# A change to a kernel

A Trainium2 kernel in Tile for eight cores. Each change is traced through the code before it is run; then its result is given, and at the end why.

## The inputs

From the reference program:

~~~python
kernel_name = 'mk_adaln_d1_jaxref_r8_d39bb7'
~~~

The reference program's inputs, by name, type and shape, before any split over the cores:

~~~text
L0_attn_x: bfloat16 [4, 1024, 128]
L0_attn_w_qkv: bfloat16 [384, 128]
L0_attn_w_proj: bfloat16 [128, 128]
L0_attn_b_proj: bfloat16 [128]
L0_ffn_g1: bfloat16 [128]
L0_ffn_g2: bfloat16 [128]
L0_ffn_wq: bfloat16 [128, 1024]
L0_ffn_wk: bfloat16 [128, 256]
L0_ffn_wv: bfloat16 [128, 256]
L0_ffn_wo: bfloat16 [1024, 128]
L0_ffn_router_w: bfloat16 [128, 8]
L0_ffn_router_b: bfloat16 [8]
L0_ffn_w1: bfloat16 [8, 128, 256]
L0_ffn_w2: bfloat16 [8, 128, 256]
L0_ffn_w3: bfloat16 [8, 256, 128]
L0_c: bfloat16 [4, 128]
L0_wmod: bfloat16 [128, 768]
~~~

## The kernel

This version passes the check below. Parts that the changes do not touch are left out, as marked.

~~~python
import numpy as np
import concourse.bass as bass
from concourse import mybir
from concourse.libnrt import (
    PhysicalAddress,
    get_dma_mask_from_physical,
    logical_to_physical_core_id,
)
DT = mybir.dt
F32, F32R, F16, BF16, U32 = DT.float32, DT.float32r, DT.float16, DT.bfloat16, DT.uint32
ACT = mybir.ActivationFunctionType
ALU = mybir.AluOpType
AX = mybir.AxisListType
ET = mybir.EngineType
CHIP = [list(range(8))]
SHIFT = 15.0
GROUPS = [[0], [1, 7], [2, 6], [3, 5], [4]]
def input_shard_spec():
    return {
        "L0_attn_x": (("core_a", "core_b"), None, None),
        "L0_c": (("core_a", "core_b"), None),
    }
def _tables():
# ... lines 24 to 37 left out
    for p in range(2):
        q = 8 * a + 4 * p + jj
        for slot in range(2):
            pp = p if slot == 0 else 1 - p
            k = 8 * a + 4 * pp + jj
            hid = np.where(k[None, :] <= q[:, None], 0.0, -60000.0)
            for half in range(2):
                mask[p, 64 * half : 64 * half + 64, 64 * slot : 64 * slot + 64] = hid
    import ml_dtypes
    lower = np.triu(np.ones((128, 128), np.float32), 1)
# ... lines 48 to 63 left out
    t32[:, 128:144] = np.tile(np.arange(8), 2)[None]
# ... lines 65 to 68 left out
def kernel(tc, ins, outs):
# ... lines 70 to 75 left out
    with ExitStack() as es:
        sb = es.enter_context(tc.tile_pool(name="sb", bufs=1))
        ps = es.enter_context(tc.tile_pool(name="ps", bufs=1, space=bass.MemoryType.PSUM))
        wk_pool = es.enter_context(tc.tile_pool(name="wk", bufs=2))
        def S(shape, dt, name, **kw):
            return sb.tile(shape, dt, name=name, **{"tag": name, **kw})
        def W(shape, dt, tag, bufs=2):
            return wk_pool.tile(shape, dt, name=tag, tag=tag, bufs=bufs)
        turn = [0]
        def P1(name, tag=None):
            if tag is None:
                turn[0] += 1
                tag = "op"[turn[0] % 2]
            return ps.tile([128, 512], F32, name=name, tag=tag, bufs=2)
        def P2(name):
            return ps.tile([128, 2, 512], F32, name=name, tag="S", bufs=2)
        V, G, A, T = nc.vector, nc.gpsimd, nc.scalar, nc.tensor
        mm = T.matmul
        PE_, AC_, DV_, PO_ = ET.PE, ET.Activation, ET.DVE, ET.Pool
# ... lines 95 to 128 left out
        dma(out=rope[:], in_=rope_d[:, :, :, :][bass.ds(par, 1)].rearrange("o q s u -> q (o s) u"))
        t16 = S([128, 1216], F16, "t16")
        dma(out=t16[:], in_=t16_d[:, :, :][bass.ds(pid, 1)].rearrange("o q u -> q (o u)"))
        maskt = t16[:, 0:128]
# ... lines 133 to 149 left out
        iota0 = t32[:, 128:144]
        iota1 = t32[:, 144:160]
        identb = S([128, 128], BF16, "identb")
        ones16 = S([128, 128], F16, "ones16")
        onesb = S([128, 128], BF16, "onesb")
        mhalf = S([128, 8], F32, "mhalf")
        warm = S([128, 1], F32, "warm")
        warmp = S([128, 1], F32, "warmp")
        onep = S([128, 1], F32, "onep")
        V.memset(onep[:], 1.0)
        shiftb = S([128, 1], F32, "shiftb")
        id2 = S([128, 64], F16, "id2")
        wqs = S([128, 1024], BF16, "wqs")
        wks = S([128, 256], BF16, "wks")
        G.memset(mhalf[:], -0.5)
        G.tensor_tensor(warmp[:], onep[:], mhalf[:, 0:1], op=ALU.pow)
        G.memset(onesb[:], 1.0)
        G.memset(wo[0:127, :, 128:129], 0.0)
        idle = S([128, 512], BF16, "idle")
        V.memset(idle[:], 0.0)
        def keep_warm(n, tag=None):
            p = P2("pidle")[:, 0, :] if tag == "S" else P1("pidle", tag)[:]
            for _ in range(n):
                mm(p, lhsT=idle[:, 0:128], rhs=idle[:], start=True, stop=True)
# ... lines 174 to 177 left out
        ce = S([128, 1], F32, "ce")
        half = {}
        def x_tile(eng, t):
            return xb16[t // 2 % 2][:, bass.ds((half[eng] if t < 4 else 2 - half[eng]) + t % 2, 1), :].rearrange("q o e -> q (o e)")
        def row(r):
            return r.rearrange("q (o e) -> q o e", o=1).to_broadcast([128, 4, 128])
# ... lines 184 to 188 left out
        def bn(t):
            V.bn_stats(st1[:, t, :], x_tile(V, t))
        def aggr(a):
            for t in range(a, a + 2):
                V.bn_aggr(mv1[:, t, :], st1[:, t, :])
        def ln_rstd(a):
            V.tensor_scalar(mv1[:, a : a + 2, 1], mv1[:, a : a + 2, 1], 1e-5, None, ALU.add)
            G.tensor_tensor(rs1[:, a : a + 2], mv1[:, a : a + 2, 1], mhalf[:, 0:2], op=ALU.pow)
        def ln_shift(a):
            V.scalar_tensor_tensor(nb1[:, a : a + 2], mv1[:, a : a + 2, 0], -1.0, rs1[:, a : a + 2], ALU.mult, ALU.mult)
        def ln_apply(t, act):
            if act:
                A.activation(xn[:, t, :], x_tile(A, t), ACT.Identity, bias=nb1[:, t : t + 1], scale=rs1[:, t : t + 1])
            else:
                V.tensor_scalar(xn[:, t, :], x_tile(V, t), mv1[:, t, 0:1], rs1[:, t : t + 1], ALU.subtract, ALU.mult)
# ... lines 204 to 206 left out
        D1 = S([128, 1], F32, "D1")
        sa16 = S([128, 1], F16, "sa16")
        Ah = S([128, 128], F16, "Ah")
        Al = S([128, 128], F16, "Al")
        sc1 = float(1.0 / np.sqrt(np.float32(8.0)))
        wT = S([128, 2, 128], BF16, "wT")
        avec = S([128, 2], F32, "avec")
        xTh = S([128, 1024], F16, "xTh")
        xTl = S([128, 1024], F16, "xTl")
        Qh = S([128, 512], F16, "Qh")
        Ql = S([128, 512], F16, "Ql")
        slb = S([128, 2, 128], BF16, "slb")
        own = slice(0, 512)
        def pxt_mm(pt, t):
            T.transpose(pt[:, 128 * (t % 4) : 128 * (t % 4) + 128], xn[:, t, :], identf)
        def xt_hi(pt, hf):
            A.activation(xTh[:, 512 * hf : 512 * hf + 512], pt[:], ACT.Copy, scale=D1[:])
        def xt_lo(pt, hf):
            cs = slice(512 * hf, 512 * hf + 512)
            V.scalar_tensor_tensor(xTl[:, cs], pt[:], D1[:], xTh[:, cs], ALU.mult, ALU.subtract)
        bound = S([128, 64], F32, "bound")
        rwf = S([128, 8], F32, "rwf")
# ... lines 229 to 232 left out
        def front():
            half[V] = V.partition_id() % 2 * 2
            A.activation(ce[:], cT[:], ACT.Exp, scale=-1.0)
            half[A] = A.partition_id() % 2 * 2
            bn(0)
            bn(1)
# ... lines 239 to 242 left out
            V.reciprocal(ce[:], ce[:])
            A.activation(cf[:], cT[:], ACT.Copy, scale=ce[:])
            A.activation(sl[:, 0:1], cT[:], ACT.Copy, scale=ce[:])
            A.activation(sl[:, 1:2], sl[:, 0:1], ACT.Identity, scale=-1.0, bias=cf[:])
            keep_warm(3, "p")
            pA = P1("pA", "o")
# ... lines 249 to 264 left out
            ln_apply(1, True)
            A.activation(Ah[:], pA[:, 0:128], ACT.Copy, scale=sc1)
            ln_apply(2, True)
            aggr(6)
# ... lines 269 to 304 left out
            xt_lo(pt1, 1)
            A.activation(Qh[:], pq, ACT.Identity, bias=avec[:, 0:1])
            pT = ps.tile([128, 2, 128], BF16, name="pT", tag="p", bufs=2)
            T.transpose(pT[:, 0, :], wqkv[:, 2, :], identb[:])
            T.transpose(pT[:, 1, :], wp[:], identb[:])
            V.scalar_tensor_tensor(Ql[:], pq, avec[:, 0:1], Qh[:], ALU.add, ALU.subtract)
            A.copy(wT[:], pT[:])
            G.tensor_scalar(gcol[:], gc16[:], float(np.sqrt(128.0)), None, ALU.mult)
            for hf in range(2):
                r = slice(64 * hf, 64 * hf + 64)
# ... lines 315 to 326 left out
        rb = S([128, 128], F32, "rb")
        wpg = S([128, 2, 128], F16, "wpg")
        wpgf = S([128, 128], F32, "wpgf")
        xbase = S([128, 4, 128], F32, "xbase")
        def modulate_mm():
            pmb = P1("pmb", "o")
            for k in range(2):
                mm(pmb[:], lhsT=slb[:, k, :], rhs=wmod[:, 256:768], start=(k == 0), stop=(k == 1))
            A.copy(mods[:], pmb[:].rearrange("q (i e) -> q i e", i=4))
        def modulate1():
            V.tensor_scalar(gt[:], gview, 0.0, 2.0, ALU.is_ge, ALU.mult)
            V.scalar_tensor_tensor(ab[:], gview, -1.0, gview, ALU.mult, ALU.max)
        def modulate2():
            V.tensor_scalar(gview, ab[:], 0.25, None, ALU.max)
            V.scalar_tensor_tensor(gview, gt[:], 1.0, gview, ALU.subtract, ALU.mult)
            G.tensor_tensor(wpgf[:], wpT, ga, op=ALU.mult)
            G.tensor_copy(wpg[:, 0, :], wpgf[:])
            G.tensor_tensor(wpg[:, 1, :], wpgf[:], wpg[:, 0, :], op=ALU.subtract)
# ... lines 345 to 357 left out
        g2gb = S([128, 128], F32, "g2gb")
        w3g = S([128, 8, 2, 128], F16, "w3g")
        V1 = S([128, 8, 256], F32R, "V1")
        x1 = S([128, 4, 128], F32, "x1")
        eps_root = float(np.sqrt(128e-6))
        hhx = S([128, 4, 129], F32, "hhx")
        G.memset(hhx[:, :, 128:129], eps_root)
        hh = hhx[:, :, 0:128]
        tn = S([128, 4, 128], F32, "tn")
        tT = S([128, 2, 512], F16, "tT")
        tP = S([128, 2, 512], F16, "tP")
        mx = S([128, 4], F32, "mx")
        rsum = S([128, 4], F32, "rsum")
# ... lines 371 to 374 left out
        def values1(hf):
            pvv = P1("pvv", "o")
            for t in range(4):
                kb = 4 * hf + t
                for i, xt in enumerate((xTh, xTl)):
                    mm(pvv[:, 128 * t : 128 * t + 128], lhsT=xt[:, 128 * kb : 128 * kb + 128], rhs=wvT, start=(i == 0), stop=(i == 1))
            pvr = pvv[:].rearrange("q (t d) -> q t d", t=4)
            vs = V1[:, 4 * hf : 4 * hf + 4, :]
            A.copy(vs[:, :, 0:128], pvr)
            return pvr, vs
        def values2(pvr, vs):
            V.tensor_tensor(vs[:, :, 128:256], pvr, vs[:, :, 0:128].bitcast(F32), op=ALU.subtract)
        def scores1(j):
            qs = slice(128 * j, 128 * j + 128)
            sp = P2("s1")
            for hf in range(2):
                cs = slice(512 * hf, 512 * hf + 512)
                mm(sp[:, hf, :], lhsT=Qh[:, qs], rhs=xTh[:, cs], start=True, stop=False)
                mm(sp[:, hf, :], lhsT=Qh[:, qs], rhs=xTl[:, cs], start=False, stop=False)
            for hf in range(2):
                cs = slice(512 * hf, 512 * hf + 512)
                mm(sp[:, hf, :], lhsT=Ql[:, qs], rhs=xTh[:, cs], start=False, stop=True)
            V.tensor_reduce(mx[:, j : j + 1], sp[:], axis=AX.XY, op=ALU.max, negate=True)
            pe = W([128, 1024], F32, "big", bufs=4)
            return sp, pe
        def exp1(j, sp, pe):
            A.activation(pe[:], sp[:].rearrange("q a b -> q (a b)"), ACT.Exp, bias=mx[:, j : j + 1], accum_out=rsum[:, j : j + 1])
            return pe
        def flip1(j, pe):
            PT = W([128, 8, 128], F32R, "big", bufs=4)
# ... lines 405 to 417 left out
        def weigh1(j, PT):
            po = P1("po1", "o")
            for kb in range(8):
                mm(po[:, 0:256], lhsT=PT[:, kb, :], rhs=V1[:, kb, :], start=(kb == 0), stop=(kb == 7))
            return po
        def scale1(j, po):
            r = rsum[:, j : j + 1]
            on = W([128, 128], F32, "on1")
            onh = W([128, 2, 128], F16, "onh1")
            A.activation(onh[:, 0, :], po[:, 0:128], ACT.Copy, scale=r)
            V.scalar_tensor_tensor(on[:], po[:, 0:128], r, onh[:, 0, :], ALU.mult, ALU.subtract)
            return onh, on
        def scale2(j, po, onh, on):
            V.scalar_tensor_tensor(onh[:, 1, :], po[:, 128:256], rsum[:, j : j + 1], on[:], ALU.mult, ALU.add)
        def residual1(j, onh):
            p = P1("p2", "op"[j % 2])
            for i, (l, r) in enumerate(((0, 0), (0, 1), (1, 0))):
                mm(p[:, 0:128], lhsT=onh[:, l, :], rhs=wpg[:, r, :], start=(i == 0), stop=(i == 2))
            V.tensor_tensor(x1[:, j, :], p[:, 0:128], xbase[:, j, :], op=ALU.add)
        def rstd2(j):
            V.tensor_scalar(rs2[:, j : j + 1], mv2[:, j, 1:2], 1e-5, None, ALU.add)
            G.tensor_tensor(rs2[:, j : j + 1], rs2[:, j : j + 1], mhalf[:, 0:1], op=ALU.pow)
        def norm2(j):
            V.scalar_tensor_tensor(hh[:, j, :], hh[:, j, :], rs2[:, j : j + 1], sbr, ALU.mult, ALU.add)
        def square2(j):
            jk = W([128, 129], F32, "junk")
            A.activation(jk[:], hhx[:, j, :], ACT.Square, accum_out=ss2[:, j : j + 1])
            G.tensor_tensor(ss2[:, j : j + 1], ss2[:, j : j + 1], mhalf[:, 0:1], op=ALU.pow)
        def turned(i, j):
            return tT[:, i, :].rearrange("c (d j) -> c j d", j=4)[:, j, :]
        def turn2(j):
            p = P1("ptt", "op"[j % 2])
            T.transpose(p[:, 0:128], tn[:, j, :], identf)
            A.activation(turned(0, j), p[:, 0:128], ACT.Copy, scale=g1c)
            return p
        with tc.manual_schedule(engines={PE_, AC_, DV_, PO_}):
# ... lines 454 to 483 left out
        G.tensor_tensor(g2gb[:], rows16[:, 1, :], gb, op=ALU.mult)
        G.tensor_scalar(g2gb[:], g2gb[:], float(np.sqrt(128.0)), None, ALU.mult)
        gathered = [S([128, 8, 256], BF16, f"gathered{half}", tag=("xn", "gathered")[half]) for half in range(2)]
        with tc.collective(replica_groups=CHIP, shared_outs=[tP[:]], sems=1, alternate_barrier_sems=True) as cc:
            for arm in tc.SwitchCoreId([ET.Pool], n=128):
# ... lines 489 to 492 left out
        def rotary(p1, p2, slot, eng=None):
            c, s = rope[:, 2 * slot, :], rope[:, 2 * slot + 1, :]
            m1 = W([128, 512], F32, "m1", bufs=5)
            m2 = W([128, 512], F32, "m2")
            V.tensor_tensor(m1[:], p1[:], c, op=ALU.mult)
            V.tensor_tensor(m2[:], p2[:], s, op=ALU.mult)
            (eng or G).tensor_tensor(m1[:], m1[:], m2[:], op=ALU.add)
            return m1[:].rearrange("c (k u) -> c k u", u=64)
        def raw_begin(w, blk, t, tag):
            p = proj(w, blk, t, tag)
            raw = W([128, 512], F32, "raw")
            swp = W([128, 512], F32, "swp")
            A.copy(raw[:], p[:])
            for h in range(2):
                for k in range(2):
                    a, b = 64 * h + 32 * k, 64 * h + 32 * (1 - k)
                    dma(out=swp[a : a + 32, :], in_=raw[b : b + 32, :])
            return raw, swp
        def raw_cos(rs, slot, eng):
            m1 = W([128, 512], F32, "m1", bufs=5)
            eng.tensor_tensor(m1[:], rs[0][:], rope[:, 2 * slot, :], op=ALU.mult)
            return m1, rs[1]
        def raw_sin(rs, slot):
            V.tensor_tensor(rs[1][:], rs[1][:], rope[:, 2 * slot + 1, :], op=ALU.mult)
            G.tensor_tensor(rs[0][:], rs[0][:], rs[1][:], op=ALU.add)
            return rs[0][:].rearrange("c (k u) -> c k u", u=64)
        def split(mv, hi, lo, eng=None):
            A.copy(hi, mv)
            (eng or G).tensor_tensor(lo, mv, hi, op=ALU.subtract)
        def proj(w, blk, t, tag, p=None):
            p = P1("pj", tag) if p is None else p
            for i in range(2):
                mm(p[:], lhsT=w[:, 128 * blk : 128 * blk + 128], rhs=t[:, i, :], start=(i == 0), stop=(i == 1))
            return p
        kh = S([128, 2, 8, 2, 64], F16, "kh")
        kl = S([128, 2, 8, 2, 64], F16, "kl")
        tB = S([128, 2, 8, 128], F16, "tB")
        def gather_t(slot, t, eng):
            for i in range(2):
                eng(tB[:, i, :, 64 * slot : 64 * slot + 64], t[:, i, :].rearrange("c (k u) -> c k u", u=64))
        def k_rot(m, slot, tag, eng):
            t = (tT, tP)[slot]
            return rotary(proj(wk, m, t, tag), proj(wks, m, t, tag), slot, eng)
        def k_split(mv, m, slot, eng=None):
            split(mv, kh[:, m, :, slot, :], kl[:, m, :, slot, :], eng)
        def attend_all(safe):
            qh = S([128, 8, 512], F16, "qh", tag="b2")
            ql = S([128, 8, 512], F16, "ql", tag="b3")
            va = S([128, 8, 4, 128], F32R, "va", tag="b1")
            V.memset(va[:, :, :, 127:128].bitcast(F32), 1.0)
            def q_rot(blk, tag, eng):
                return rotary(proj(wq, blk, tT, tag), proj(wqs, blk, tT, tag), 0, eng)
            def q_split(mv, blk):
                split(mv, *(t[:, blk, :].rearrange("c (k u) -> c k u", u=64) for t in (qh, ql)))
            def values_mm(kp, tag):
                p = P1("pvp", tag)
                for kk in range(2):
                    kb = 2 * kp + kk
                    for i in range(2):
                        mm(p[:, 256 * kk : 256 * kk + 256], lhsT=tB[:, i, kb, :], rhs=wv[:], start=(i == 0), stop=(i == 1))
                return p
            def value_views(kp, p):
                return p[:].rearrange("q (k h v) -> q k h v", k=2, h=4), va[:, 2 * kp : 2 * kp + 2, :, :]
            def values_hi(kp, p):
                pr, dst = value_views(kp, p)
                A.copy(dst[:, :, :, 0:64], pr)
            def values_lo(kp, p):
                pr, dst = value_views(kp, p)
                V.tensor_tensor(dst[:, :, :, 64:127], pr[:, :, :, 0:63], dst[:, :, :, 0:63].bitcast(F32), op=ALU.subtract)
            def values(kp, tag):
                p = values_mm(kp, tag)
                values_hi(kp, p)
                values_lo(kp, p)
# ... lines 566 to 571 left out
            def row_max(blk):
                m = blk % 2
                D = S([128, 512], BF16, "Dmax")
# ... lines 575 to 591 left out
            def scores(blk, gi, D):
# ... lines 593 to 607 left out
                if D is None:
                    A.activation(pe[:, :, 0:off], sp[:, :, 0:off], ACT.Exp, scale=0.125, bias=shiftb[:])
                else:
                    A.activation(pe[:, :, 0:off], sp[:, :, 0:off], ACT.Exp, scale=0.125)
                return parts, pe
            def hide(parts, pe):
                for kb, o, n in parts:
                    d = pe[:, :, o : o + 64]
                    V.tensor_tensor(d, d.bitcast(F32), bound[:].rearrange("q (o u) -> q o u", o=1).to_broadcast([128, 2, 64]), op=ALU.min)
            def weigh(blk, gi, parts, pe, oo):
                m = blk % 2
                for kb, o, n in parts:
                    for h in range(2):
                        mm(oo[h][:, 64 * kb : 512], lhsT=va[:, kb, 2 * m + h, :], rhs=pe[:, h, o : o + n], start=(kb == 0), stop=(gi == 4), skip_group_check=True)
# ... lines 622 to 643 left out
            def project(blk, h, pair, wide=False):
                pys = []
                both = P2("pyw") if wide else None
                for jp in range(2):
                    pyv = (both[:, jp, 0:258] if wide else P1("py", "p")[:, 0:258]).rearrange("q (j e) -> q j e", j=2)
                    for jj in range(2):
                        for i, o_ in enumerate(pair):
                            mm(pyv[:, jj, :], lhsT=o_[:, 2 * jp + jj, :], rhs=wo[:, 2 * blk + h, :], start=(i == 0), stop=(i == 1))
                    pys.append(pyv)
                return pys
            def add_head(blk, h, pys, spread_=False):
# ... lines 655 to 658 left out
                for j in range(4):
                    py, ri = pys[j // 2][:, j % 2, 0:128], rinv[:, head, j : j + 1]
                    if spread_ and j >= 2:
                        t_ = W([128, 128], F32, "on1")
                        A.activation(t_[:], py, ACT.Copy, scale=ri)
                        G.tensor_tensor(acc[:, j, :], t_[:], base[:, j, :], op=ALU.add)
                    else:
# ... lines 666 to 669 left out
            with tc.manual_schedule(engines={PE_, AC_, DV_, PO_}):
# ... lines 671 to 674 left out
                    def keys(t, c):
                        return t[:].rearrange("c (k u) -> c k u", u=64)[:, c]
# ... lines 677 to 683 left out
                    def part(out_, in_, table, c):
                        V.tensor_tensor(keys(out_, c), keys(in_, c), keys(table, c), op=ALU.mult)
                    def join(a, b, c, eng):
                        eng.tensor_tensor(keys(a, c), keys(a, c), keys(b, c), op=ALU.add)
                    def k_high(a, slot, c):
                        hi, lo = kh[:, 0, c, slot, :], kl[:, 0, c, slot, :]
                        A.copy(hi, keys(a, c))
                        return lo, keys(a, c), hi
# ... lines 692 to 742 left out
                        todo[n].append((wk, 1, (tT, tP)[slot], slot, None))
                rows, work, ready = {}, [], []
                def finish(item, mv):
                    w, blk_, t, slot, dst = item
                    if dst is None:
                        k_split(mv, blk_, slot)
                    else:
                        q_split(mv, blk_)
                for i, (n, blk, gi) in enumerate(items):
                    cur = nxt
                    if i + 1 < len(items):
                        n2, b2, g2 = items[i + 1]
                        if safe and g2 == 0:
                            Ds[b2] = row_max(b2)
                        nxt = scores(b2, g2, Ds.get(b2))
                    if gi == 0:
                        oo = (P1("oA", "o"), P1("oB", "o"))
                        if n == 0:
                            values(3, "p")
                            rs1_ = raw_cos(rs1_, 0, G)
                        else:
                            work = [(it, raw_begin(*it[0:3], "p")) for it in todo.get(n, [])]
                    if n == 0 and gi == 1:
                        values(1, "p")
                        values(2, "p")
                    if n == 0 and gi == 2:
                        work = [(it, raw_begin(*it[0:3], "p")) for it in todo[0]]
                    turn_ = {(5, 3): (4, 0), (6, 0): (4, 1), (6, 3): (5, 0), (7, 0): (5, 1), (7, 3): (6, 0), (7, 4): (6, 1)}.get((n, gi))
                    if 0 < n < 5 and gi in (1, 3):
                        turn_ = (n - 1, gi // 2)
                    late = gi == 1
                    for k in range(2):
                        if turn_ is not None and late == k:
                            pys = project(order[turn_[0]], turn_[1], rows[turn_[0]][turn_[1]], n == 7 and gi == 4)
                        if k == 0:
                            weigh(blk, gi, *cur, oo)
                    if gi < 4:
                        hide(*nxt)
                    if n > 0 and gi == 0:
                        ready.extend((it, raw_sin(rs, it[3])) for it, rs in later)
                    if turn_ is not None:
                        add_head(order[turn_[0]], turn_[1], pys, n == 7 and gi == 3)
                    if n == 0 and gi == 0:
                        mv1_ = raw_sin(rs1_, 0)
                    if n == 0 and gi == 1:
                        finish(it1, mv1_)
                    if gi in (1, 2) and ready:
                        finish(*ready.pop(0))
                    if gi == 3:
                        work = [(it, raw_cos(rs, it[3], G if k == 0 else V)) for k, (it, rs) in enumerate(work)]
                    if 3 <= n <= 6 and gi == 3 and not safe:
                        for e in (2 * n - 6, 2 * n - 5):
                            G.tensor_tensor(w3g[:, e], w3[:, e], gb.rearrange("q (o e) -> q o e", o=1).to_broadcast([128, 2, 128]), op=ALU.mult)
                    if gi == 4:
                        rows[n] = done = evac(oo, n == 7, nxt, work[0:1], ready)
                        later, work = work[1:], []
                    if n == 7 and gi == 0 and not safe:
                        for g_ in gathered:
                            G.memset(g_[:], 0.0)
                keep_warm(2, "S")
                pys = []
                for h in range(2):
                    for jp in range(2):
                        py = P1("py", "po"[h])[:, 0:258].rearrange("q (j e) -> q j e", j=2)
                        for jj in range(2):
                            for i, o_ in enumerate(done[h]):
                                mm(py[:, jj, :], lhsT=o_[:, 2 * jp + jj, :], rhs=wo[:, 14 + h, :], start=(i == 0), stop=(i == 1))
                        pys.append(py)
                keep_warm(3, "S")
                for h in range(2):
                    for jp in range(2):
                        V.reciprocal(rinv[:, 14 + h, 2 * jp : 2 * jp + 2], pys[2 * h + jp][:, :, 128])
                    for j in range(4):
                        py, ri = pys[2 * h + j // 2][:, j % 2, 0:128], rinv[:, 14 + h, j : j + 1]
                        if h == 0 and j >= 2:
                            t_ = W([128, 128], F32, "on1")
                            A.activation(t_[:], py, ACT.Copy, scale=ri)
                            G.tensor_tensor(acc[:, j, :], t_[:], acc[:, j, :], op=ALU.add)
                        else:
                            V.scalar_tensor_tensor(acc[:, j, :], py, ri, acc[:, j, :], ALU.mult, ALU.add)
            return accx, rinv
        ov = out[:, :, :].rearrange("b (d k h j) e -> h k d b (j e)", k=2, h=2, j=2)
        def moe(accx, rinv):
            acc = accx[:, :, 0:128]
            four = [128, 4, 2, 8]
            def over8(a):
                return a.rearrange("q j (k o) -> q j k o", o=1).to_broadcast(four)
            def over4(a):
                return a.rearrange("q (o k x) -> q o k x", o=1, k=2).to_broadcast(four)
            def flat(a):
                return a[:].rearrange("q j k x -> q j (k x)")
            def over_channels(p, col):
                for j in range(4):
                    mm(p[:, 128 * j : 128 * j + 128], lhsT=col(j).to_broadcast([128, 128]), rhs=identb[:], start=True, stop=True)
                return p
            yT = S([128, 512], F32, "yT")
            yT16 = S([128, 512], F16, "yT16")
            msq = S([128, 4], F32, "msq")
            rstd = S([128, 4], F32, "rstd")
            lg = S([128, 4, 8], F32, "lg")
            mx8 = S([128, 4, 8], F32, "mx8")
            ix8 = S([128, 4, 8], U32, "ix8")
            oh = S(four, F32, "oh12")
            ohc = S(four, F32, "ohc")
            ohs = S(four, F32, "ohs")
            ohv = S(four, F32, "ohv")
            cnt = S([128, 32], BF16, "cnt")
            okr = S([128, 64], F32, "okr")
            oks = S([128, 1], F32, "oks")
            call = S([128, 8, 32], BF16, "call")
            sc = S([128, 4, 2], F32, "sc")
            sw = S([128, 4, 2], F32, "sw")
            base = S([128, 4, 128], F32, "base")
            ag = S([128, 4, 128], F32, "ag")
            cum = S([128, 4, 16], F32, "cum")
            val = S([128, 4, 16], F32, "val")
            best = S([128, 4, 1], F16, "best")
            rst16 = S([128, 4], F16, "rst16")
            yR = S([128, 512], F16, "yR")
            B = S([128, 512], F16, "B")
            kept = S([128, 4, 16], F32, "kept")
            wy = S([128, 4], F32, "wy")
            wx = S([128, 4], F32, "wx")
            mk = S([128, 8, 512], F16, "mk", tag="b2")
            xm = S([128, 8, 512], F16, "xm", tag="b3")
            gm = S([128, 2, 8, 512], F16, "gm", tag="b1")
            fo = [S([128, 2, 128], BF16, f"fo{half}") for half in range(2)]
            G.memset(cnt[:], 0.0)
            with tc.manual_schedule(engines={PE_, AC_, DV_, PO_}):
                jk = W([128, 129], F32, "junk")
                for t in range(4):
                    A.activation(jk[:], accx[:, t, :], ACT.Square, accum_out=msq[:, t : t + 1])
                for c in (slice(0, 2), slice(2, 4)):
                    G.tensor_tensor(rstd[:, c], msq[:, c], mhalf[:, 0:2], op=ALU.pow)
                G.tensor_tensor(base[:], acc, row(gb), op=ALU.mult)
                G.tensor_tensor(base[:], base[:], x1[:], op=ALU.add)
                r4 = rstd[:].rearrange("q (j o) -> q j o", o=1)
                pt = [P1("pyt", "po"[k]) for k in range(2)]
                for j in range(4):
                    T.transpose(pt[j // 2][:, 128 * (j % 2) : 128 * (j % 2) + 128], acc[:, j, :], identf)
                rflat = rinv[:].rearrange("q h j -> q (h j)")
                V.tensor_scalar(okr[:], rflat, 1e-35, None, ALU.is_ge)
                A.copy(yT[:, 0:256], pt[0][:, 0:256])
                V.tensor_copy(yT[:, 256:512], pt[1][:, 0:256])
                keep_warm(2, "S")
                pl = P1("pl", "o")
                for j in range(4):
                    mm(pl[:, 8 * j : 8 * j + 8], lhsT=yT[:, 128 * j : 128 * j + 128], rhs=rwg[:], start=True, stop=True)
                V.scalar_tensor_tensor(okr[:], rflat, 1e28, okr[:], ALU.is_le, ALU.mult)
                V.tensor_reduce(oks[:], okr[:], axis=AX.X, op=ALU.add)
                V.tensor_scalar(cnt[:, 16:17], oks[:], 63.5, None, ALU.is_lt)
                A.activation(yT16[:], yT[:], ACT.Copy, scale=g2c)
                A.copy(rst16[:], rstd[:])
                pR = over_channels(P2("pover")[:, 0, :], lambda j: rst16[:, j : j + 1])
                keep_warm(8, "o")
                V.tensor_tensor(lg[:], pl[:, 0:32].rearrange("q (j x) -> q j x", j=4), r4.to_broadcast([128, 4, 8]), op=ALU.mult)
                V.tensor_tensor(lg[:], lg[:], rbf[:].rearrange("q (o x) -> q o x", o=1).to_broadcast([128, 4, 8]), op=ALU.add)
                for j in range(4):
                    V.max(mx8[:, j, :], lg[:, j, :])
                for j in range(4):
                    V.max_index(ix8[:, j, :], mx8[:, j, :], lg[:, j, :])
                V.tensor_tensor(oh[:], over4(iota0), over8(ix8[:, :, 0:2]), op=ALU.is_equal)
                with nc.allow_low_precision(reason="counts of at most four are exact"):
                    V.tensor_reduce(cnt[:, 0:16], oh[:].rearrange("q j k x -> q (k x) j"), axis=AX.X, op=ALU.add)
                V.tensor_tensor(sc[:, :, 0], mx8[:, :, 1], mx8[:, :, 0], op=ALU.subtract)
                A.activation(sc[:, :, 1], sc[:, :, 0], ACT.Exp)
                A.activation(warm[:], sc[:, 0, 0:1], ACT.Gelu)
                V.tensor_copy(ohc[:, 0], oh[:, 0])
                V.tensor_tensor(ohv[:], oh[:], over4(iota1), op=ALU.mult)
                for j in range(1, 4):
                    V.tensor_tensor(ohc[:, j], ohc[:, j - 1], oh[:, j], op=ALU.add)
                V.tensor_tensor(ohc[:, :, 1, :], ohc[:, :, 1, :], ohc[:, :, 0, :], op=ALU.add)
                V.tensor_tensor(ag[:], acc, row(g2gb[:]), op=ALU.mult)
            with tc.collective(replica_groups=CHIP, shared_outs=[call[:]], sems=1) as cc:
                inc = cc.remote_dma_broadcast_einops(call[:], cnt[:], remote_sem=cc.sems[0], repeat="R p f -> S p R f")
                cc.wait_inc(cc.sems[0], inc, acquire=[call[:]])
            with tc.manual_schedule(engines={PE_, AC_, DV_, PO_}):
                pc = P1("pc", "p")
                for r in range(8):
                    cr = count[:, 128 * r : 128 * r + 128]
                    mm(pc[:, 0:16], lhsT=cr, rhs=call[:, r, 0:16], start=(r == 0), stop=False, skip_group_check=True)
                    mm(pc[:, 8:16], lhsT=cr, rhs=call[:, r, 0:8], start=False, stop=(r == 7), skip_group_check=True)
                mm(pc[:, 16:24], lhsT=onesb[:], rhs=call[:, :, 16], start=True, stop=True, skip_group_check=True)
                keep_warm(2, "o")
                V.tensor_tensor(cum[:], flat(ohc), pc[:, 0:16].rearrange("q (o x) -> q o x", o=1).to_broadcast([128, 4, 16]), op=ALU.add)
                V.scalar_tensor_tensor(val[:], cum[:], 512.0, flat(ohv), ALU.is_lt, ALU.mult)
                with nc.allow_low_precision(reason="expert numbers are exact"):
                    V.tensor_reduce(best[:], val[:], axis=AX.X, op=ALU.max)
                pB = over_channels(P1("pover", "p"), lambda j: best[:, j, :])
                keep_warm(4, "o")
                V.tensor_tensor(yR[:], yT16[:], pR[:], op=ALU.mult)
                for c in (slice(0, 256), slice(256, 512)):
                    A.copy(B[:, c], pB[:, c])
                badf = S([128, 1], F32, "badf")
                badi = S([128, 1], DT.int32, "badi")
                pab = P2("pab")
                pq = [P2("pq")[:, 0, :], P1("pq1", "o")]
                halves = [slice(0, 256), slice(256, 512)]
                def spread(e, half):
                    cs = halves[half]
                    V.tensor_scalar(mk[:, e, cs], B[:, cs], float(e + 1), None, ALU.is_equal)
                    next(steps, lambda: None)()
                    V.tensor_tensor(xm[:, e, cs], mk[:, e, cs], yR[:, cs], op=ALU.mult)
                def hidden(e):
                    for hb in range(2):
                        for k, w in enumerate((w1, w2)):
                            mm(pab[:, k, halves[hb]], lhsT=w[:, e, 128 * hb : 128 * hb + 128], rhs=xm[:, e, 0:256], start=(e == 0 and hb == 0), stop=(e == 7), skip_group_check=True)
                def hidden_quarter(e, g):
                    for k, w in enumerate((w1, w2)):
                        for hb in range(2):
                            o = 128 * (2 * k + hb)
                            mm(pq[g][:, o : o + 128], lhsT=w[:, e, 128 * hb : 128 * hb + 128], rhs=xm[:, e, 256 + 128 * g : 384 + 128 * g], start=(e == 0 and o == 0), stop=(e == 7), skip_group_check=True)
                def gelu_in(srcs, between=None):
                    a1s = [W([128, 256], F32, "a1", bufs=4) for _ in srcs]
                    gels = [W([128, 256], F16, "gel", bufs=4) for _ in srcs]
                    for t_, (a_, b_) in zip(a1s, srcs):
                        A.copy(t_[:], a_)
                    if between is not None:
                        between()
                    for t_, (a_, b_) in zip(a1s, srcs):
                        V.tensor_tensor(t_[:], t_[:], b_, op=ALU.mult)
                    for t_, g_ in zip(a1s, gels):
                        A.activation(g_[:], t_[:], ACT.Gelu)
                    return gels
                def select(hb, cs, gel, e0, n, eng):
                    g_ = gel.rearrange("q (o t) -> q o t", o=1).to_broadcast([128, n, cs.stop - cs.start])
                    eng.tensor_tensor(gm[:, hb, e0 : e0 + n, cs], mk[:, e0 : e0 + n, cs], g_, op=ALU.mult)
                outputs = [0] * 4
                def output(js, hb, e0, n):
                    for j in js:
                        for e in range(e0, e0 + n):
                            outputs[j] += 1
                            mm(py[j][:, 0:128], lhsT=gm[:, hb, e, 128 * j : 128 * j + 128], rhs=w3g[:, e, hb, :], start=(outputs[j] == 1), stop=(outputs[j] == 16))
                def finish(half):
                    for jj in range(2):
                        j = 2 * half + jj
                        V.scalar_tensor_tensor(fo[half][:, jj, :], py[j][:, 0:128], wy[:, j : j + 1], base[:, j, :], ALU.mult, ALU.add)
                steps = iter((
                    lambda: V.tensor_scalar(sw[:, :, 0], sc[:, :, 1], 1.0, None, ALU.add),
                    lambda: V.reciprocal(sw[:, :, 0], sw[:, :, 0]),
                    lambda: V.tensor_tensor(sw[:, :, 1], sc[:, :, 1], sw[:, :, 0], op=ALU.mult),
                    lambda: V.tensor_tensor(ohs[:], oh[:], over8(sw[:]), op=ALU.mult),
                    lambda: V.scalar_tensor_tensor(kept[:], cum[:], 512.0, flat(ohs), ALU.is_lt, ALU.mult),
                    lambda: V.tensor_reduce(wy[:], kept[:], axis=AX.X, op=ALU.add),
                    lambda: V.tensor_scalar(wx[:], wy[:], -1.0, 1.0, ALU.mult, ALU.add),
                    lambda: V.tensor_tensor(wx[:], wx[:], rstd[:], op=ALU.mult),
                    lambda: V.tensor_reduce(badf[:], pc[:, 16:24], axis=AX.X, op=ALU.add),
                    lambda: V.tensor_copy(badi[:], badf[:]),
                ))
                for e in range(8):
                    spread(e, 0)
                    hidden(e)
                for e in range(4):
                    spread(e, 1)
                    for g in range(2):
                        hidden_quarter(e, g)
                for j in range(2):
                    A.activation(ag[:, j, :], ag[:, j, :], ACT.Copy, scale=wx[:, j : j + 1])
                G.tensor_tensor(base[:, 0:2, :], base[:, 0:2, :], ag[:, 0:2, :], op=ALU.add)
                def more_base():
                    for j in range(2, 4):
                        A.activation(ag[:, j, :], ag[:, j, :], ACT.Copy, scale=wx[:, j : j + 1])
                gels = [g_[:] for g_ in gelu_in([(pab[:, 0, h_], pab[:, 1, h_]) for h_ in halves], more_base)]
                for e in range(4, 8):
                    spread(e, 1)
                    hidden_quarter(e, 0)
                for e in range(4, 8):
                    hidden_quarter(e, 1)
                py = [P1("py3", "p"), P1("py3", "o"), P1("py3", "p"), P2("py3")[:, 0, :]]
                quarters = [slice(256, 384), slice(384, 512)]
                first = halves[0]
                select(0, first, gels[0], 4, 4, G)
                select(1, first, gels[1], 5, 3, G)
                G.tensor_tensor(base[:, 2:4, :], base[:, 2:4, :], ag[:, 2:4, :], op=ALU.add)
                select(0, first, gels[0], 0, 4, V)
                output((0, 1), 0, 0, 4)
                gq = gelu_in([(pq[0][:, 0:256], pq[0][:, 256:512])])
                select(1, first, gels[1], 0, 5, V)
                output((0, 1), 0, 4, 4)
                output((0, 1), 1, 0, 5)
                gq += gelu_in([(pq[1][:, 0:256], pq[1][:, 256:512])])
                hid = [slice(0, 128), slice(128, 256)]
                output((0, 1), 1, 5, 3)
                select(1, quarters[1], gq[1][:, hid[1]], 4, 4, G)
                select(0, quarters[0], gq[0][:, hid[0]], 0, 8, V)
                output((2,), 0, 0, 8)
                select(1, quarters[0], gq[0][:, hid[1]], 0, 8, V)
                output((2,), 1, 0, 8)
                finish(0)
                output((3,), 1, 4, 4)
                for e in (0, 4):
                    select(0, quarters[1], gq[1][:, hid[0]], e, 4, V)
                    output((3,), 0, e, 4)
                select(1, quarters[1], gq[1][:, hid[1]], 0, 4, V)
                output((3,), 1, 0, 4)
                finish(1)
            with tc.collective(replica_groups=CHIP, shared_outs=[g_[:] for g_ in gathered], sems=2, alternate_barrier_sems=True) as cc:
                for arm in tc.SwitchCoreId([ET.Pool], n=256):
                    lg_ = arm.logical
                    r = lg_ % 8
                    ph0 = logical_to_physical_core_id(lg_ - r, arm.node_id_4, trn_type="TRN2")
                    me = arm.pa.phys
                    pa = PhysicalAddress.from_phys(ph0)
                    mask = get_dma_mask_from_physical(me, ph0)
                    use = [i for i in range(16) if mask >> i & 1][:8]
                    for half in range(2):
                        cc.remote_dma(gathered[half][:, r, :], fo[half][:].rearrange("d j e -> d (j e)"), remote_sem=cc.sems[half], pid=pa.pnc, routing_id=pa.rid, dma_engine_mask=sum(1 << i for i in use))
                    if r == 0:
                        for half in range(2):
                            cc.wait_inc(cc.sems[half], 64, acquire=[gathered[half][:]])
            for half in range(2):
                for k in range(2):
                    (nc.sync, nc.scalar)[k].dma_start(out=ov[half, k], in_=gathered[half][:].rearrange("d (b k) f -> k d b f", k=2)[k])
            return badi
        badi = moe(*attend_all(False))
        bad = nc.values_load(badi[0:1, 0:1], min_val=0, max_val=1024)
        with tc.If(bad > 0):
            moe(*attend_all(True))
~~~

## The check

Each version is built for the chip and then run in the instruction-level simulator with its race detector on. The run must end, and the outputs must be finite and agree with the reference within bounds. A version can fail by a data race, a semaphore race, a deadlock, NaN or inf, wrong values, a read of memory that it has not written, or a refusal by the build. The simulator fills memory that was never written with NaN and refuses most reads of bytes that still belong to an earlier tile. Tile gives a tile its slot at its first write; tiles of one tag take their slots in the order in which the code first writes them, while other ready work may be reordered; a deadlock over slots is found when the kernel is built.

## Change 1, to the kernel above

~~~diff
--- before.py
+++ after.py
@@ -940,7 +940,8 @@
                 halves = [slice(0, 256), slice(256, 512)]
                 def spread(e, half):
                     cs = halves[half]
-                    V.tensor_scalar(mk[:, e, cs], B[:, cs], float(e + 1), None, ALU.is_equal)
+                    if half == 0:
+                        V.tensor_scalar(mk[:, e, cs], B[:, cs], float(e + 1), None, ALU.is_equal)
                     next(steps, lambda: None)()
                     V.tensor_tensor(xm[:, e, cs], mk[:, e, cs], yR[:, cs], op=ALU.mult)
                 def hidden(e):
@@ -989,6 +990,11 @@
                     lambda: V.tensor_reduce(badf[:], pc[:, 16:24], axis=AX.X, op=ALU.add),
                     lambda: V.tensor_copy(badi[:], badf[:]),
                 ))
+                for e0 in range(0, 8, 2):
+                    away = W([128, 2, 256], F16, "away")
+                    for k in range(2):
+                        A.activation(away[:, k, :], B[:, 256:512], ACT.Abs, scale=-1.0, bias=iota1[:, e0 + k : e0 + k + 1])
+                    A.activation(mk[:, e0 : e0 + 2, 256:512], away[:], ACT.Relu, scale=-1.0, bias=onep[:])
                 for e in range(8):
                     spread(e, 0)
                     hidden(e)
@@ -1016,8 +1022,8 @@
                 G.tensor_tensor(base[:, 2:4, :], base[:, 2:4, :], ag[:, 2:4, :], op=ALU.add)
                 select(0, first, gels[0], 0, 4, V)
                 output((0, 1), 0, 0, 4)
+                select(1, first, gels[1], 0, 5, V)
                 gq = gelu_in([(pq[0][:, 0:256], pq[0][:, 256:512])])
-                select(1, first, gels[1], 0, 5, V)
                 output((0, 1), 0, 4, 4)
                 output((0, 1), 1, 0, 5)
                 gq += gelu_in([(pq[1][:, 0:256], pq[1][:, 256:512])])
~~~

### Trace

1. The hunks in order.
 - Hunk 1: in `spread`, the DVE write of `mk[:, e, cs]` now runs only for `half == 0`. `next(steps, ...)` and the `xm` product stay.
 - Hunk 2: four trips on ScalarE. Each takes `away`, F16 [128,2,256], from `wk` (two slots). It writes it with two Abs activations from `B[:, 256:512]` and `iota1`, then writes `mk[:, e0:e0+2, 256:512]` by Relu with `onep`.
 - Hunk 3: `select(1, first, gels[1], 0, 5, V)` moves ahead of the first `gq = gelu_in(...)`.

2. Is every removed mask element written again? Trip e0=0 writes experts 0 and 1, e0=2 writes 2 and 3, e0=4 writes 4 and 5, e0=6 writes 6 and 7, all at columns 256:512. `spread(e, 0)` still writes columns 0:256 for all eight. So 8 x 512 are covered before any `xm` product or `select` reads them.

3. Are the values the same? Abs gives |iota1[e] - B|, because the Trainium skill's ScalarE page has ACTIVATE compute func(scale * in + bias). The `_tables` line for columns 144:160 is left out. The printed use settles the values: `ohv = oh * iota1`, its maximum is `best`, and `spread` compares that with `float(e + 1)`, so column e must hold e+1 for the passing code to route. Both k halves meet the same comparison, and only columns 0 to 7 are used.
 For e=0, B=1: away 0, Relu(1)=1. For B=0: away 1, Relu(0)=0. For e=7, B=3: away 5, Relu(-4)=0. For e=3, B=4: 1. B holds integers 0 to 8, exact in F16, so the mask is exactly 0 or 1.

4. Are the operands legal? `B[:, 256:512]` is [128,256], matching `away[:, k, :]`. `away[:]` is [128,2,256], matching the `mk` slice. All are SBUF. The biases are [128,1] slices: `onep` is F32, set by `V.memset(onep[:], 1.0)`, and `iota1` views `t32`, whose declaration is left out but which `ohv` already reads as a numeric table. The ScalarE page lists abs and relu among the cheap fillers of the table sets, and Gelu's set serves them here. That closes the operand question.

5. Who writes B first? `A.copy(B[:, c], pB[:, c])` writes both halves earlier on ScalarE. Tile tracks the read-after-write and places its wait; queue order alone is not relied on.

6. Can `away` block? Trips 0 and 1 take two slots. Trip 2 needs the tile of trip 0 released, and its only reader is trip 0's Relu, earlier on the same queue. Trip 3 likewise follows trip 1's Relu. No DVE or PE work written after these trips is needed, so no cycle forms here.

7. Does the first write of `mk` move? It does: from DVE to the ScalarE Relu. `mk` shares tag "b2" with `qh`, so that Relu waits for the last reader of `qh`, which belongs to attention. Attention ended before the count exchange that produces `pc`, so nothing later on ScalarE is required. `xm` and `gm` are on "b3" and "b1", unaffected. Different column ranges of `mk` then come from two engines, with no overlapping writes.

8. Do the queues cross? ScalarE runs twelve new activations, then the `ag` scalings, which need `wx`. DVE produces `wx` as steps 7 and 8, during `spread(6, 0)` and `spread(7, 0)`; those need `B[:, 0:256]` only. `spread(0, 1)` then needs the first Relu, already ahead of the `ag` work. The step count is still 8+4+4=16 calls for ten lambdas, so `badi` is written.

9. Does hunk 3 break an order? The moved select reads `gels[1]` and `mk` columns 0:256 and writes `gm[:, 1, 0:5, 0:256]`; all its inputs come from the earlier `gelu_in`. The Pool select covers experts 5 to 7 of the same row, disjoint. `gelu_in` for `pq[0]` has its DVE multiply merely later. "a1" and "gel" total 2+1+1=4 tiles for four slots, so no release is awaited. `output((0, 1), 1, 0, 5)` still follows. PSUM slot takers on "S", "o" and "p" are first written in unchanged order.

10. Space: `away` adds 2 x 1024 bytes per partition. Left-out tiles prevent a total, and the growth is small. The `tc.If` copy of `moe` uses the same tags.

11. Weighing: nothing traced yields a fault. The riskiest new access is `spread(e, 1)` reading a ScalarE-written mask, closed by the Relu over `mk[:, e0 : e0 + 2, 256:512]` traced ahead of it. The remaining doubt is 2 KiB of SBUF and the unseen table line. The forecast is a pass.

Verdict before the run: it passes the check (chance of passing: 88 in 100).

### Result

The version passed the check.

## Why change 1 passed

A near version read memory that it had not written, or went out of bounds:

~~~text
concourse.bass_interp.WorkerFailure: Worker process crashed during simulation: 1 (exit code 1), 2 (exit code 1), 3 (exit code 1), 4 (exit code 1), 5 (exit code 1), 6 (exit code 1), 7 (exit code 1), 8 (exit code 1)
Worker 1 raised RuntimeError: Attempt to read data for sbuf tensor mk_2137 (id: 266) accessed memory that's potentially conflicting with
- qh_771 (line 81, id: 110)
(The other workers' errors are in this exception's `raised`, and on stderr.)
~~~

From that version to this one:

~~~diff
--- before.py
+++ after.py
@@ -991,4 +991,9 @@
                     lambda: V.tensor_copy(badi[:], badf[:]),
                 ))
+                for e0 in range(0, 8, 2):
+                    away = W([128, 2, 256], F16, "away")
+                    for k in range(2):
+                        A.activation(away[:, k, :], B[:, 256:512], ACT.Abs, scale=-1.0, bias=iota1[:, e0 + k : e0 + k + 1])
+                    A.activation(mk[:, e0 : e0 + 2, 256:512], away[:], ACT.Relu, scale=-1.0, bias=onep[:])
                 for e in range(8):
                     spread(e, 0)
@@ -998,9 +1003,4 @@
                     for g in range(2):
                         hidden_quarter(e, g)
-                for e0 in range(0, 8, 2):
-                    away = W([128, 2, 256], F16, "away")
-                    for k in range(2):
-                        A.activation(away[:, k, :], B[:, 256:512], ACT.Abs, scale=-1.0, bias=iota1[:, e0 + k : e0 + k + 1])
-                    A.activation(mk[:, e0 : e0 + 2, 256:512], away[:], ACT.Relu, scale=-1.0, bias=onep[:])
                 for j in range(2):
                     A.activation(ag[:, j, :], ag[:, j, :], ACT.Copy, scale=wx[:, j : j + 1])
~~~

The order of writing and reading the mask is where this could most easily have broken. `spread` now writes `mk` only under `if half == 0:`, while `spread(e, 1)` still reads `mk[:, e, cs]` over columns 256:512 to form `xm`. The sole writer of those columns is the Relu `A.activation(mk[:, e0 : e0 + 2, 256:512], away[:], ACT.Relu, ...)`. In this version its four trips stand before `for e in range(8): spread(e, 0)`, so experts 0 to 7 are covered before any such read is traced, and Tile makes the reads wait for those writes.

The near version differs only in the place of that block: after the `for e in range(4): spread(e, 1)` loop. There `spread(0, 1)` reads columns that nothing has yet written as `mk`. The tile shares its slot with `qh` through `tag="b2"`. `mk` already owned the slot through the first halves, but its second-half bytes still carried the old tile's data. The message says so: a read of `mk_2137` "potentially conflicting with" `qh_771`. The reading line is not named; in the code's order `spread(0, 1)` is the first to read those bytes, and `spread(e, 0)` reads only columns 0:256.

The deciding rule comes from the check's statement and the message: most reads of bytes that still belong to an earlier tile are refused, this one among them. A dependency covers only writes traced before the read.

On a chip. No chip run of this version is shown, and a pass in the simulator leaves that open.

The trace in hindsight. The forecast was right. Steps 2 and 8 decided it: the Relus cover all eight experts and stand ahead of `spread(e, 1)`. Step 7 noted that `mk` shares "b2" with `qh`, the tile named in the near version's message.

Recounted: 16 calls against ten lambdas, four "a1" tiles for four slots, and 2 x 1024 bytes for `away` all hold. Step 9 is wrong in one clause: only `gels[1]` comes from the earlier `gelu_in`, while `mk` columns 0:256 come from the compares in `spread(e, 0)`. Those also stand earlier in the code, so its conclusion holds.

Step 3 leaned on the left-out table line, inferring iota1 from its printed use. Step 10 could form no space total. The pass settles both for the build and these inputs.

To carry over. When a write is taken out of a helper and made elsewhere for part of a tile, check that the new block stands in the code before the first read of that part, above all where the tile takes its slot from an earlier tile by tag.
